# A change to a kernel

A Trainium2 kernel in Tile for eight cores. Each change is traced through the code before it is run; then its result is given, and at the end why.

## The inputs

From the reference program:

~~~python
kernel_name = 'mk_seq_preln_d2_jaxref_r8_5289cd'
~~~

The reference program's inputs, by name, type and shape, before any split over the cores:

~~~text
L0_attn_x: bfloat16 [8, 512, 256]
L0_attn_Wq: bfloat16 [256, 256]
L0_attn_bq: bfloat16 [256]
L0_attn_Wk: bfloat16 [256, 256]
L0_attn_bk: bfloat16 [256]
L0_attn_Wv: bfloat16 [256, 256]
L0_attn_bv: bfloat16 [256]
L0_attn_Wo: bfloat16 [256, 256]
L0_attn_bo: bfloat16 [256]
L0_ffn_Wr: bfloat16 [16, 256]
L0_ffn_bias: bfloat16 [16]
L0_ffn_Wg: bfloat16 [16, 256, 128]
L0_ffn_Wu: bfloat16 [16, 256, 128]
L0_ffn_Wd: bfloat16 [16, 128, 256]
L0_ffn_sWg: bfloat16 [256, 128]
L0_ffn_sWu: bfloat16 [256, 128]
L0_ffn_sWd: bfloat16 [128, 256]
L1_attn_W_attn: bfloat16 [256, 768]
L1_attn_b_attn: bfloat16 [768]
L1_attn_W_proj: bfloat16 [256, 256]
L1_attn_b_proj: bfloat16 [256]
L1_ffn_gate_weight: bfloat16 [32, 256]
L1_ffn_gate_up_proj: bfloat16 [32, 192, 256]
L1_ffn_down_proj: bfloat16 [32, 256, 96]
~~~

## The kernel

This version passes the check below.

~~~python
import numpy as np
import ml_dtypes
import concourse.bass as bass
import concourse.tile as tile
from concourse import mybir
BF = mybir.dt.bfloat16
HF = mybir.dt.float16
F32 = mybir.dt.float32
ALU = mybir.AluOpType
ACTF = mybir.ActivationFunctionType
AX = mybir.AxisListType
P = 128
D = 256
S = 512
H = 16
NCORES = 8
CH = 256
NCH = 2
HALL = [list(range(8))]
def input_shard_spec():
    c8 = ("core_a", "core_b", "hbm")
    return {
        "L0_attn_x": (c8, None, None),
        "L1_ffn_gate_up_proj": (c8, None, None),
        "L1_ffn_down_proj": (c8, None, None),
    }
NSUB = 14
ZMIN = 3e-4
FILL = 0.6
PM = 1.8
LATE = {"a01": 0.0, "m00": 0.05, "a10": 0.1, "m01": 0.1, "a11": 0.2, "m10": 0.3}
def _constants():
    hf = np.float16
    ident = np.eye(P, dtype=np.float32).astype(hf)
    sel = np.zeros((32, 4, P), np.float32)
    for m in range(4):
        for p in range(P):
            sel[(m * P + p) // 96, m, p] = 1.0
    identb = np.eye(P, dtype=np.float32).astype(ml_dtypes.bfloat16)
    tok = np.arange(S)
    posk = np.zeros((P, S), np.float32)
    poskd = np.zeros((P, S), np.float32)
    posq = np.zeros((4, P, S), np.float32)
    slopes = 2.0 ** (-0.5 * np.arange(1, H + 1))
    hi = slopes.astype(hf).astype(np.float64)
    lo = (slopes - hi).astype(hf).astype(np.float64)
    thr = [-(-(r + 1) * P // NSUB) for r in range(NSUB - 1)]
    loc = tok % P
    sub = sum((loc >= t).astype(np.int64) for t in thr)
    for j in range(4):
        b = 32 * j + 16
        posk[b + 0] = tok
        posk[b + 1] = tok
        posk[b + 2] = 1.0
        for r in range(NSUB - 1):
            poskd[b + 3 + r] = loc >= thr[r]
        for g in range(4):
            h = 4 * g + j
            posq[g, b + 0] = hi[h]
            posq[g, b + 1] = lo[h]
            posq[g, b + 2] = -slopes[h] * tok - (1.0 + 4.5 * slopes[h])
            for r in range(NSUB - 1):
                posq[g, b + 3 + r] = np.where(sub == r, -30000.0, 0.0)
    posq = np.ascontiguousarray(posq.transpose(1, 0, 2))
    posk2 = np.ascontiguousarray(np.stack([posk, poskd], axis=1))
    return ident, identb, posk2.astype(hf), posq.astype(hf), sel.astype(hf)
class K:
    pass
def kernel(tc, ins, outs):
    nc = tc.nc
    out = outs[0]
    x_in = ins["L0_attn_x"]
    ident_np, identb_np, posk_np, posq_np, sel_np = _constants()
    c_ident = nc.inline_tensor(ident_np, name="c_ident")
    c_identb = nc.inline_tensor(identb_np, name="c_identb")
    c_posk = nc.inline_tensor(posk_np, name="c_posk")
    c_sel = nc.inline_tensor(sel_np, name="c_sel")
    c_posq = nc.inline_tensor(posq_np, name="c_posq")
    scr = [[nc.dram_tensor(f"scr_{l}_{c}", [16 if l == 0 else 32, CH], HF) for c in range(NCH)] for l in range(2)]
    from contextlib import ExitStack, nullcontext
    with ExitStack() as es:
        cp = es.enter_context(tc.tile_pool(name="const", bufs=1))
        wk = es.enter_context(tc.tile_pool(name="work", bufs=3))
        bg = es.enter_context(tc.tile_pool(name="big", bufs=2))
        pt_pool = es.enter_context(tc.tile_pool(name="ptp", bufs=16))
        psp = es.enter_context(tc.psum_pool(name="ps", bufs=1))
        pvp = es.enter_context(tc.psum_pool(name="pvp", bufs=1))
        yp = es.enter_context(tc.psum_pool(name="yp", bufs=1))
        class PS:
            def tile(self, shape, dt, name, tag):
                return psp.tile(shape, dt, name=name, tag=tag, bufs=4 if tag == "mo" else 2)
        ps = PS()
        def const(shape, dt, name):
            return cp.tile(shape, dt, name=name, tag=name)
        xb = const([P, 4, D], BF, "xb")
        xv = x_in[0].rearrange("(t p) d -> p t d", p=P)
        nc.sync.dma_start(out=xb[:, 0:2, :], in_=xv[:, 0:2, :])
        def load_sq(name, ap, eng):
            t = const([P, 2, D], BF, name) if name not in ("wq0", "wk0") else wk.tile([P, 2, D], BF, name=name, tag="th")
            eng.dma_start(out=t[:], in_=ap.rearrange("(p k) n -> p k n", k=2))
            return t
        def row(name, ap, n, eng):
            t = const([1, n], BF, name)
            eng.dma_start(out=t[:], in_=ap.unsqueeze(0))
            return t
        def row_bc(name, ap, n, eng):
            t = const([P, n], BF, name)
            eng.dma_start(out=t[:], in_=ap.partition_broadcast(P))
            return t
        wk0 = load_sq("wk0", ins["L0_attn_Wk"][:, :], nc.scalar)
        wq0 = load_sq("wq0", ins["L0_attn_Wq"][:, :], nc.sync)
        ident = const([P, P], HF, "ident")
        nc.scalar.dma_start(out=ident[:], in_=c_ident[:, :])
        bq0 = row("bq0", ins["L0_attn_bq"][:], D, nc.sync)
        posk = const([P, 2, S], HF, "posk")
        posq = const([P, 4, S], HF, "posq")
        nc.sync.dma_start(out=posk[:], in_=c_posk[:, :, :])
        nc.sync.dma_start(out=posq[:, :, 0:CH], in_=c_posq[:, :, 0:CH])
        wv0 = load_sq("wv0", ins["L0_attn_Wv"][:, :], nc.sync)
        bv0 = row_bc("bv0", ins["L0_attn_bv"][:], D, nc.sync)
        nc.sync.dma_start(out=xb[:, 2:4, :], in_=xv[:, 2:4, :])
        nc.sync.dma_start(out=posq[:, :, CH:S], in_=c_posq[:, :, CH:S])
        gu = ins["L1_ffn_gate_up_proj"]
        prep = bg.tile([P, 4608], BF, name="prep", tag="big")
        gnat = prep[:, 0:1536].rearrange("p (a c h) -> p a c h", a=2, c=3)
        segs = []
        for i3 in range(3):
            f0 = i3 * P
            while f0 < (i3 + 1) * P:
                e = f0 // 96
                n = min((e + 1) * 96, (i3 + 1) * P) - f0
                segs.append((i3, f0 - i3 * P, e, f0 - e * 96, n))
                f0 += n
        identb = const([P, P], BF, "identb")
        nc.sync.dma_start(out=identb[:], in_=c_identb[:, :])
        for (i3, p0, e, i0, n) in segs:
            nc.sync.dma_start(out=gnat[p0:p0 + n, :, i3, :], in_=gu[e].rearrange("(two i) h -> i two h", two=2)[i0:i0 + n])
        dnat = prep[:, 1536:2304].rearrange("p (e k i) -> p e k i", e=4, k=2)
        nc.sync.dma_start(out=dnat, in_=ins["L1_ffn_down_proj"].rearrange("e (p k) i -> p e k i", k=2))
        bo0 = row_bc("bo0", ins["L0_attn_bo"][:], D, nc.sync)
        wo0 = load_sq("wo0", ins["L0_attn_Wo"][:, :], nc.sync)
        wr0n = const([16, D], BF, "wr0n")
        nc.sync.dma_start(out=wr0n[:], in_=ins["L0_ffn_Wr"][:, :])
        sel = const([32, 4, P], HF, "sel")
        nc.sync.dma_start(out=sel[:], in_=c_sel[:, :, :])
        rb0 = row_bc("rb0", ins["L0_ffn_bias"][:], 16, nc.sync)
        swg = const([P, 2, P], BF, "swg")
        nc.sync.dma_start(out=swg[:], in_=ins["L0_ffn_sWg"].rearrange("(p k) i -> p k i", k=2))
        swu = const([P, 2, P], BF, "swu")
        nc.sync.dma_start(out=swu[:], in_=ins["L0_ffn_sWu"].rearrange("(p k) i -> p k i", k=2))
        swd = const([P, D], BF, "swd")
        nc.sync.dma_start(out=swd[:], in_=ins["L0_ffn_sWd"][:, :])
        wg0 = const([P, 16, 2, P], BF, "wg0")
        wu0 = const([P, 16, 2, P], BF, "wu0")
        wd0 = const([P, 16, D], BF, "wd0")
        for a in range(0, 16, 4):
            nc.sync.dma_start(out=wg0[:, a:a + 4], in_=ins["L0_ffn_Wg"][a:a + 4].rearrange("e (p k) i -> p e k i", k=2))
            nc.sync.dma_start(out=wu0[:, a:a + 4], in_=ins["L0_ffn_Wu"][a:a + 4].rearrange("e (p k) i -> p e k i", k=2))
            nc.sync.dma_start(out=wd0[:, a:a + 4, :], in_=ins["L0_ffn_Wd"][a:a + 4].rearrange("e p h -> p e h"))
        wat = const([P, 2, 3 * D], BF, "wat")
        nc.sync.dma_start(out=wat[:], in_=ins["L1_attn_W_attn"].rearrange("(p k) n -> p k n", k=2))
        bat = row("bat", ins["L1_attn_b_attn"][:], 3 * D, nc.sync)
        bv1 = row_bc("bv1", ins["L1_attn_b_attn"][2 * D:3 * D], D, nc.sync)
        wo1 = load_sq("wo1", ins["L1_attn_W_proj"][:, :], nc.sync)
        bo1 = row_bc("bo1", ins["L1_attn_b_proj"][:], D, nc.sync)
        wr1n = const([32, D], BF, "wr1n")
        nc.sync.dma_start(out=wr1n[:], in_=ins["L1_ffn_gate_weight"][:, :])
        onesp = const([P, 1], BF, "onesp")
        nc.vector.memset(onesp[:], 1.0)
        ones1 = const([1, 1], BF, "ones1")
        nc.vector.memset(ones1[:], 1.0)
        shift1 = const([P, 1], F32, "shift1")
        nc.vector.memset(shift1[:], -2.0)
        mhalf = const([P, 2], F32, "mhalf")
        nc.vector.memset(mhalf[:], -0.5)
        def pad_weight(name, src, scale):
            t = wk.tile([P, 2, H, 32], BF, name=name, tag=name[:3], bufs=1)
            yield "V", 0.5
            nc.vector.memset(t[:].rearrange("p k h r -> p (k h r)").bitcast(F32), 0.0)
            for k in range(2):
                yield "V", 0.3
                nc.vector.tensor_scalar(out=t[:, k, :, 0:16], in0=src[:, k, :].rearrange("p (h r) -> p h r", r=16), scalar1=scale, scalar2=None, op0=ALU.mult)
            return t
        def pad_bias(name, src, scale):
            r = wk.tile([1, H, 32], BF, name=name + "_r", tag="brow", bufs=1)
            nc.vector.memset(r[:].rearrange("p h r -> p (h r)").bitcast(F32), 0.0)
            nc.vector.tensor_scalar(out=r[:, :, 0:16], in0=src.rearrange("p (h r) -> p h r", r=16), scalar1=scale, scalar2=None, op0=ALU.mult)
            yield "V", 0.5
            yield "T", 0.5, (("mo", 1),)
            pt = ps.tile([P, 4], F32, name="pb", tag="mo")
            for g in range(4):
                nc.tensor.matmul(pt[:, g:g + 1], lhsT=r[:, 4 * g:4 * g + 4, :], rhs=ones1[:], start=True, stop=True)
            t = const([P, 4], F32, name)
            yield "V", 0.2, (), ("mo",)
            nc.vector.tensor_copy(out=t[:], in_=pt[:])
            return t
        def transpose_small(name, src, e):
            t = const([P, 2, e], BF, name)
            yield "T", 0.3, (("mo", 1),)
            pt = ps.tile([P, 2, e], BF, name="tsm", tag="mo")
            for k in range(2):
                nc.tensor.transpose(pt[:, k, :], src[:, k::2], identb[0:e, 0:e])
            yield "V", 0.2, (), ("mo",)
            nc.vector.tensor_copy(out=t[:], in_=pt[:])
            return t
        L = [K(), K()]
        for l in range(2):
            c = L[l]
            c.l = l
            c.E = 16 if l == 0 else 32
            c.kT = const([P, 4, S], HF, f"kT{l}")
            c.kTd = const([P, 4, S], HF, "kTd") if l == 0 else c.kT
            c.va = const([P, 4, H, 17], HF, f"va{l}")
        qz = [const([P, 4, 4, CH], HF, f"qz{c}") for c in range(NCH)]
        def zero_qz(c):
            for g in range(4):
                nc.gpsimd.memset(qz[c][:, g].rearrange("p j n -> p (j n)").bitcast(F32), 0.0)
        zero_qz(0)
        xt = [const([P, D], F32, f"x{t}") for t in range(4)]
        zt = const([P, P], HF, "zt")
        nc.vector.memset(zt[:].bitcast(F32), 0.0)
        pvt = pvp.tile([P, H * 17 + P], F32, name="pvt", tag="pv")
        pvv = pvt[:, 0:H * 17].rearrange("p (h r) -> p h r", r=17)
        fl = pvt[:, H * 17:]
        def warm_up(n, start=False):
            for q in range(n):
                nc.tensor.matmul(fl, lhsT=zt[:, 0:P], rhs=zt[:, 0:P], start=start and q == 0, stop=True, skip_group_check=True)
        warm_up(48, True)
        def prep_attn(l, wk0=wk0, wq0=wq0):
            c = L[l]
            if l == 0:
                c.wq = yield from pad_weight("wqp0", wq0, 0.25)
                c.wk = yield from pad_weight("wkp0", wk0, 1.0)
                c.bq = yield from pad_bias("bqp0", bq0[:], 0.25)
                c.wv, c.bv, c.wo, c.bo = wv0[:], bv0, wo0, bo0
            else:
                c.wq = yield from pad_weight("wqp1", wat[:, :, 0:D], 0.25)
                c.wk = yield from pad_weight("wkp1", wat[:, :, D:2 * D], 1.0)
                c.bq = yield from pad_bias("bqp1", bat[:, 0:D], 0.25)
                c.wv, c.bv, c.wo, c.bo = wat[:, :, 2 * D:3 * D], bv1, wo1, bo1
            yield "V", 0.2
            nc.vector.memset(c.va[:, :, :, 16:17], 1.0)
        w1mine = prep[:, 2304:4608].rearrange("p (m n) -> p m n", m=3)
        w1 = const([P, NCORES, 3, 768], BF, "w1")
        def prep_moe1():
            for m in range(3):
                yield "T", 0.5, (("mo", 1),)
                pt = ps.tile([P, 2, 2, P], BF, name="wtp", tag="mo")
                for a in range(2):
                    for k in range(2):
                        nc.tensor.transpose(pt[:, a, k, :], gnat[:, a, m, k::2], identb[:])
                yield "A", 0.6, (), ("mo",)
                nc.scalar.activation(out=w1mine[:, m, 0:512], in_=pt[:].rearrange("p a k n -> p (a k n)"), func=ACTF.Copy)
                pk = wk.tile([P, 2, P], BF, name="pk", tag="pk")
                for (i3, p0, e, i0, n) in segs:
                    if i3 == m:
                        yield "V", 0.2
                        nc.vector.tensor_copy(out=pk[:, :, p0:p0 + n], in_=dnat[:, e, :, i0:i0 + n])
                yield "T", 0.3, (("mo", 1),)
                pt = ps.tile([P, 2, P], BF, name="wtp2", tag="mo")
                for k in range(2):
                    nc.tensor.transpose(pt[:, k, :], pk[:, k, :], identb[:])
                yield "V", 0.4, (), ("mo",)
                nc.vector.tensor_copy(out=w1mine[:, m, 512:768].rearrange("p (n k) -> p k n", k=2), in_=pt[:])
            yield "G", 0.5
            with tc.collective(replica_groups=HALL, shared_outs=[w1[:]], sems=1) as cc:
                (recv,) = cc.sems
                cc.remote_dma_broadcast_einops(w1[:].rearrange("p r m n -> p r (m n)"), w1mine.rearrange("p m n -> p (m n)"), remote_sem=recv, repeat="R p f -> S p R f")
                cc.wait_inc(recv, 16, acquire=[w1[:]])
        def layernorm(tag, srcs, pst):
            st = wk.tile([P, 2, 6], F32, name="st" + tag, tag="st" + tag[0])
            mv = wk.tile([P, 2, 2], F32, name="mv" + tag, tag="mv" + tag[0])
            rs = wk.tile([P, 2], F32, name="rs" + tag, tag="rs" + tag[0])
            xn = wk.tile([P, 2, D], HF, name="xn" + tag, tag="xn" + tag[0], bufs=1)
            xnT = wk.tile([P, 2, CH], HF, name="xnT" + tag, tag="xnT" + tag[0], bufs=2 if tag[0] == "m" else 1)
            for i in range(2):
                yield "V", 0.35
                nc.vector.bn_stats(out=st[:, i, :], in_=srcs[i])
                yield "V", 0.12
                nc.vector.bn_aggr(out=mv[:, i, :], in_=st[:, i, :])
            yield "V", 0.1
            nc.vector.tensor_scalar(out=rs[:], in0=mv[:, :, 1], scalar1=1e-5, scalar2=None, op0=ALU.add)
            yield "G", 0.2
            nc.gpsimd.tensor_tensor(out=rs[:], in0=rs[:], in1=mhalf[:], op=ALU.pow)
            for i in range(2):
                yield "V", 0.25
                nc.vector.tensor_scalar(out=xn[:, i, :], in0=srcs[i], scalar1=mv[:, i, 0:1], scalar2=rs[:, i:i + 1], op0=ALU.subtract, op1=ALU.mult)
            yield "T", 0.4, ((pst, 1),)
            pt = ps.tile([P, 2, CH], HF, name="xnp" + tag, tag=pst)
            for i in range(2):
                for k in range(2):
                    nc.tensor.transpose(pt[:, k, i * P:(i + 1) * P], xn[:, i, k::2], ident[:])
            yield "A", 0.5, (), (pst,)
            nc.scalar.copy(out=xnT[:], in_=pt[:])
            return xnT
        recs = const([P, 8, H], F32, "recs")
        def norm(pv, slot, pst):
            ctx = wk.tile([P, H, 16], HF, name="ctx", tag="ctx")
            yield "V", 0.12
            nc.vector.reciprocal(out=recs[:, slot, :], in_=pv[:, :, 16])
            yield "V", 0.4, (), (pst,)
            nc.vector.tensor_tensor(out=ctx[:], in0=pv[:, :, 0:16], in1=recs[:, slot, :].unsqueeze(2).broadcast_to([P, H, 16]), op=ALU.mult)
            return ctx
        def proj(c, t0, i, ctx):
            cT = wk.tile([P, 2, P], HF, name="cT", tag="cT")
            yield "T", 0.25, (("mo", 1),)
            pt = ps.tile([P, 2, P], HF, name="cTp", tag="mo")
            cf = ctx[:].rearrange("p h r -> p (h r)")
            for k in range(2):
                nc.tensor.transpose(pt[:, k, :], cf[:, k::2], ident[:])
            yield "A", 0.35, (), ("mo",)
            nc.scalar.copy(out=cT[:], in_=pt[:])
            yield "T", 0.25, (("mo", 1),)
            po = ps.tile([P, D], F32, name="po", tag="mo")
            for k in range(2):
                nc.tensor.matmul(po[:], lhsT=cT[:, k, :], rhs=c.wo[:, k, :], start=(k == 0), stop=(k == 1))
            yield "V", 0.35, (), ("mo",)
            nc.vector.tensor_tensor(out=xt[t0 + i][:], in0=po[:], in1=xt[t0 + i][:], op=ALU.add)
        def drain(gen):
            while True:
                try:
                    next(gen)
                except StopIteration as e:
                    return e.value
        def attn_max(l, ch):
            c = L[l]
            t0 = 2 * ch
            for i in range(2):
                nk = (t0 + i + 1) * P
                pv = pvv
                for h in range(H):
                    g, j = h // 4, h % 4
                    sp = ps.tile([P, 512], F32, name="scm", tag="ps")
                    nc.tensor.matmul(sp[:, 0:nk], lhsT=qz[ch][:, g, j, i * P:(i + 1) * P], rhs=c.kT[:, g, 0:nk], start=True, stop=True)
                    sc = wk.tile([P, 512], F32, name="scs", tag="qT", bufs=1)
                    nm = wk.tile([P, 1], F32, name="nm", tag="nm")
                    nc.vector.tensor_copy(out=sc[:, 0:nk], in_=sp[:, 0:nk])
                    nc.gpsimd.affine_select(out=sc[:, nk - P:nk], in_=sc[:, nk - P:nk], pattern=[[-1, P]], compare_op=ALU.is_ge, fill=-3e38, base=0, channel_multiplier=1)
                    nc.vector.tensor_reduce(out=nm[:], in_=sc[:, 0:nk], axis=AX.X, op=ALU.max, negate=True)
                    pq = pt_pool.tile([P, 512], HF, name="pq", tag="pT0")
                    nc.scalar.activation(out=pq[:, 0:nk], in_=sc[:, 0:nk], func=ACTF.Exp, bias=nm[:])
                    tp = ps.tile([P, 4, P], HF, name="tp", tag="mo")
                    for kt in range(t0 + i + 1):
                        nc.tensor.transpose(tp[:, kt, :], pq[:, kt * P:(kt + 1) * P], ident[:])
                    pT = pt_pool.tile([P, 4, P], HF, name="pTm", tag="pT0")
                    nc.scalar.copy(out=pT[:, 0:t0 + i + 1, :], in_=tp[:, 0:t0 + i + 1, :])
                    for kt in range(t0 + i + 1):
                        nc.tensor.matmul(pv[:, h, :], lhsT=pT[:, kt, :], rhs=c.va[:, kt, h, :], start=(kt == 0), stop=(kt == t0 + i))
                drain(proj(c, t0, i, drain(norm(pv, 4 * l + t0 + i, "pv"))))
        def qkv(l, ch, pst):
            c = L[l]
            t0 = 2 * ch
            q0 = ch * CH
            srcs = [xb[:, t0 + i, :] if l == 0 else xt[t0 + i][:] for i in range(2)]
            nm = f"{l}{ch}"
            cx = K()
            def ln():
                cx.xnT = yield from layernorm("a" + nm, srcs, pst)
                cx.qT = wk.tile([P, 4, CH], HF, name="qT", tag="qT", bufs=1)
            def qk(g, which):
                w = (c.wk, c.wq)[which]
                yield "T", 0.26 if l else 0.4, ((pst, 1),)
                pt = ps.tile([P, CH], F32, name="qk", tag=pst)
                for k in range(2):
                    nc.tensor.matmul(pt[:], lhsT=w[:, k, 4 * g:4 * g + 4, :], rhs=cx.xnT[:, k, :], start=(k == 0), stop=(k == 1 and l == 1))
                if l == 0:
                    nc.tensor.matmul(pt[:], lhsT=ident[:], rhs=posk[:, 0, q0:q0 + CH] if which == 0 else posq[:, g, q0:q0 + CH], start=False, stop=True)
                if which == 0:
                    o = c.kT[:, g, q0:q0 + CH]
                    if g % 2 == 0:
                        yield "A", 0.36, (), (pst,)
                        nc.scalar.activation(out=o, in_=pt[:], func=ACTF.Copy)
                    else:
                        yield "V", 0.36, (), (pst,)
                        nc.vector.tensor_copy(out=o, in_=pt[:])
                    if l == 0:
                        yield ("G", 0.6) if g and ch == 0 else ("V", 0.22)
                        (nc.gpsimd if g and ch == 0 else nc.vector).tensor_tensor(out=c.kTd[:, g, q0:q0 + CH], in0=o, in1=posk[:, 1, q0:q0 + CH], op=ALU.add)
                elif g % 2 == 1:
                    yield "A", 0.36, (), (pst,)
                    nc.scalar.activation(out=cx.qT[:, g, :], in_=pt[:], func=ACTF.Identity, bias=c.bq[:, g:g + 1])
                else:
                    yield "V", 0.36, (), (pst,)
                    nc.vector.tensor_scalar(out=cx.qT[:, g, :], in0=pt[:], scalar1=c.bq[:, g:g + 1], scalar2=None, op0=ALU.add)
            def spread(gs):
                for j in range(4):
                    r = slice(32 * j, 32 * j + 32)
                    yield "V", 0.2 if gs.stop - gs.start == 1 else 0.27
                    nc.vector.tensor_copy(out=qz[ch][r, gs, j, :], in_=cx.qT[r, gs])
            def v(i):
                yield "T", 0.26, ((pst, 1),)
                pt = ps.tile([P, D], F32, name="vp", tag=pst)
                for k in range(2):
                    nc.tensor.matmul(pt[:], lhsT=cx.xnT[:, k, i * P:(i + 1) * P], rhs=c.wv[:, k, :], start=(k == 0), stop=(k == 1))
                yield "V", 0.4, (), (pst,)
                nc.vector.tensor_tensor(out=c.va[:, t0 + i, :, 0:16], in0=pt[:].rearrange("p (h r) -> p h r", r=16), in1=c.bv[:].rearrange("p (h r) -> p h r", r=16), op=ALU.add)
            def res():
                for i in range(2):
                    yield "G", 0.6
                    nc.gpsimd.tensor_tensor(out=xt[t0 + i][:], in0=srcs[i], in1=c.bo[:], op=ALU.add)
            n = "q" + nm
            th = [(n + "ln", (), 0, ln())]
            for g in range(4):
                for w in range(2):
                    th.append((f"{n}{'kq'[w]}{g}", (n + "ln",), 1 + 0.1 * g + 0.01 * w, qk(g, w)))
                if g < 2:
                    th.append((f"{n}z{g}", (f"{n}q{g}",), 1 + 0.1 * g, spread(slice(g, g + 1))))
                if g == 3:
                    th.append((n + "z3", (n + "q2", n + "q3"), 1.3, spread(slice(2, 4))))
            for i in range(2):
                th.append((f"{n}v{i}", (n + "ln",), 1.15, v(i)))
            th.append((n + "r", (n + "ln",), 1.5, res()))
            return th
        def attn(l, ch, pst):
            c = L[l]
            t0 = 2 * ch
            pts = {}
            nm = f"{l}{ch}"
            cx = K()
            cx.pv = cx.pv1 = None
            cx.n0 = 0
            def pv_head(pv, i, h):
                for kt in range(t0 + i + 1):
                    kp = kt // 2
                    col = (kt % 2) * CH + i * P if (kp < ch or kt % 2 == 0) else CH
                    nc.tensor.matmul(pv[:, h, :], lhsT=pts[(kp, h)][:, col:col + P], rhs=c.va[:, kt, h, :], start=(kt == 0), stop=(kt == t0 + i))
            def score(g, j, kp):
                h = 4 * g + j
                diag = kp == ch
                k0 = kp * CH
                n = CH + P if diag else 2 * CH
                pst_ = "mo" if pst == "ps" and l==1 and h < 8 and (h * (ch + 1) + kp) % 2 == 1 else pst
                yield "T", (0.25 if diag else 0.26), ((pst_, 1),)
                sp = ps.tile([P, 512], F32, name="sc", tag=pst_)
                for a in range(2):
                    m = P if (diag and a == 1) else CH
                    for (w0, w1_, kk) in (((0, P, c.kTd), (P, CH, c.kT)) if (diag and a == 0 and l == 0) else ((0, m, c.kTd if diag else c.kT),)):
                        nc.tensor.matmul(sp[:, a * CH + w0:a * CH + w1_], lhsT=kk[:, g, k0 + a * P:k0 + (a + 1) * P], rhs=qz[ch][:, g, j, CH - m + w0:CH - m + w1_], start=True, stop=True)
                yield "A", (0.46 if diag else 0.56), (), (pst_,)
                pT = pt_pool.tile([P, n], HF, name="pT", tag=f"pT{int(diag)}")
                nc.scalar.activation(out=pT[:, 0:n], in_=sp[:, 0:n], func=ACTF.Exp, bias=(0.0 if l == 0 else shift1[:]))
                if diag:
                    yield "G", 0.38
                    w = pT[:].rearrange("p (a b) -> p a b", b=P)[:, 0::2, :]
                    nc.gpsimd.affine_select(out=w, in_=w, pattern=[[0, 2], [1, P]], compare_op=ALU.is_ge, fill=0.0, base=0, channel_multiplier=-1)
                pts[(kp, h)] = pT
            def pv0(h):
                yield "T", 0.035 * (t0 + 1), (lambda: () if cx.pv is not None else (("pv", 1),))
                if cx.pv is None:
                    cx.pv = pvv
                pv_head(cx.pv, 0, h)
            def tail0():
                ctx = yield from norm(cx.pv, 4 * l + t0, "pv")
                yield from proj(c, t0, 0, ctx)
            def tail1():
                for q in range(0, H, 4):
                    yield "T", 0.12 * (t0 + 2), (((pst, 1),) if q == 0 else ())
                    if q == 0:
                        pv1 = ps.tile([P, H, 17], F32, name="pv1", tag=pst)
                    for h in range(q, q + 4):
                        pv_head(pv1, 1, h)
                cx.ctx1 = yield from norm(pv1, 4 * l + t0 + 1, pst)
            def end1():
                yield from proj(c, t0, 1, cx.ctx1)
            n = "a" + nm
            q = "q" + nm
            th = []
            for g in range(4):
                for j in range(4):
                    h = 4 * g + j
                    z = f"{q}z{max(g, 3) if g >= 2 else g}"
                    for kp in range(ch + 1):
                        th.append((f"{n}s{kp}_{h}", (z, f"{q}k{g}") if kp == ch else (z,), 2 + 0.01 * h + 0.001 * kp, score(g, j, kp)))
                    th.append((f"{n}p{h}", tuple(f"{n}s{kp}_{h}" for kp in range(ch + 1)) + (f"{q}v0",), 1.9 + 0.001 * h, pv0(h)))
            every = tuple(f"{n}p{h}" for h in range(H)) + (q + "r",)
            th.append((n + "t0", every, 0.5, tail0()))
            th.append((n + "u1", every + (f"{q}v1",), 0.6, tail1()))
            th.append((n + "t1", (n + "u1",), 0.6, end1()))
            th.append((n, (n + "t0", n + "t1"), 0, iter(())))
            return th
        def router0(ch, lg):
            e = wk.tile([P, 2, 16], F32, name="re0", tag="re0")
            m8 = wk.tile([P, 2, 8], F32, name="rm0", tag="rm0")
            nm = wk.tile([P, 2], F32, name="rn0", tag="rn0")
            z = wk.tile([P, 2], F32, name="rz0", tag="rz0")
            s = wk.tile([P, 2], F32, name="rs0", tag="rs0")
            em = wk.tile([P, 2, 16], F32, name="rem0", tag="rem0")
            ce = wk.tile([P, 2, 16], HF, name="rce0", tag="rce0")
            yield "V", 0.15, (), ("mo",)
            nc.vector.tensor_tensor(out=e[:], in0=lg[:], in1=rb0[:].unsqueeze(1).broadcast_to([P, 2, 16]), op=ALU.add)
            for i in range(2):
                yield "V", 0.11
                nc.vector.max(out=m8[:, i, :], in_=e[:, i, :])
            yield "V", 0.11
            nc.vector.tensor_scalar(out=nm[:], in0=m8[:, :, 0], scalar1=-1.0, scalar2=None, op0=ALU.mult)
            ex = wk.tile([P, 2, 16], F32, name="rex0", tag="rex0")
            for i in range(2):
                yield "A", 0.27
                nc.scalar.activation(out=ex[:, i, :], in_=e[:, i, :], func=ACTF.Exp, bias=nm[:, i:i + 1], accum_out=z[:, i:i + 1])
                yield "V", 0.11
                nc.vector.scalar_tensor_tensor(out=em[:, i, :], in0=e[:, i, :], scalar=m8[:, i, 1:2], in1=ex[:, i, :], op0=ALU.is_ge, op1=ALU.mult, accum_out=s[:, i:i + 1])
            yield "V", 0.11
            nc.vector.scalar_tensor_tensor(out=s[:], in0=z[:], scalar=1e-9, in1=s[:], op0=ALU.mult, op1=ALU.add)
            yield "V", 0.11
            nc.vector.reciprocal(out=s[:], in_=s[:])
            for i in range(2):
                yield "V", 0.11
                nc.vector.tensor_scalar(out=ce[:, i, :], in0=em[:, i, :], scalar1=s[:, i:i + 1], scalar2=0.5, op0=ALU.mult, op1=ALU.mult)
            return ce
        zer8 = const([P, 8], F32, "zer8")
        nc.vector.memset(zer8[:], 0.0)
        def router1(ch, lg):
            def w(shape, n, dt=F32):
                return wk.tile(shape, dt, name="q" + n, tag="q" + n, bufs=1)
            m = w([P, 2], "m")
            e = w([P, 2, 32], "e")
            z = w([P, 2], "z")
            p8 = w([P, 2, 8], "p8")
            s8 = w([P, 2], "s8")
            cu = w([P, 2, 8], "cu")
            a = w([P, 2, 8], "a")
            v = w([P, 2, 8], "v")
            th = w([P, 2], "th")
            em = w([P, 2, 32], "em")
            ce = w([P, 2, 32], "ce", HF)
            yield "V", 0.11
            nc.vector.tensor_reduce(out=m[:], in_=lg[:], axis=AX.X, op=ALU.max, negate=True)
            for i in range(2):
                yield "A", 0.27
                nc.scalar.activation(out=e[:, i, :], in_=lg[:, i, :], func=ACTF.Exp, bias=m[:, i:i + 1], accum_out=z[:, i:i + 1])
            yield "V", 0.11, (), ("mo",)
            nc.vector.reciprocal(out=z[:], in_=z[:])
            yield "V", 0.11
            nc.vector.tensor_tensor(out=e[:], in0=e[:], in1=z[:].unsqueeze(2).broadcast_to([P, 2, 32]), op=ALU.mult)
            for i in range(2):
                yield "V", 0.11
                nc.vector.max(out=p8[:, i, :], in_=e[:, i, :])
            for i in range(2):
                yield "V", 0.11
                nc.vector.tensor_tensor_scan(out=cu[:, i, :], data0=p8[:, i, :], data1=zer8[:], initial=0.0, op0=ALU.add, op1=ALU.add)
            yield "V", 0.11
            nc.vector.tensor_scalar(out=s8[:], in0=cu[:, :, 7], scalar1=1e-12, scalar2=None, op0=ALU.max)
            yield "V", 0.11
            nc.vector.reciprocal(out=s8[:], in_=s8[:])
            yield "V", 0.11
            nc.vector.tensor_tensor(out=cu[:], in0=cu[:], in1=s8[:].unsqueeze(2).broadcast_to([P, 2, 8]), op=ALU.mult)
            yield "V", 0.11
            nc.vector.tensor_scalar(out=a[:], in0=cu[:], scalar1=0.8, scalar2=4.0, op0=ALU.is_ge, op1=ALU.mult)
            yield "V", 0.11
            nc.vector.tensor_copy(out=v[:, :, 0], in_=p8[:, :, 0])
            yield "V", 0.11
            nc.vector.tensor_tensor(out=v[:, :, 1:8], in0=p8[:, :, 1:8], in1=a[:, :, 0:7], op=ALU.add)
            yield "V", 0.11
            nc.vector.tensor_reduce(out=th[:], in_=v[:], axis=AX.X, op=ALU.min)
            for i in range(2):
                yield "V", 0.11
                nc.vector.scalar_tensor_tensor(out=em[:, i, :], in0=e[:, i, :], scalar=th[:, i:i + 1], in1=e[:, i, :], op0=ALU.is_ge, op1=ALU.mult, accum_out=s8[:, i:i + 1])
            yield "V", 0.11
            nc.vector.tensor_scalar(out=s8[:], in0=s8[:], scalar1=1e-12, scalar2=None, op0=ALU.max)
            yield "V", 0.11
            nc.vector.reciprocal(out=s8[:], in_=s8[:])
            for i in range(2):
                yield "V", 0.11
                nc.vector.tensor_scalar(out=ce[:, i, :], in0=em[:, i, :], scalar1=s8[:, i:i + 1], scalar2=0.5, op0=ALU.mult, op1=ALU.mult)
            return ce
        bclast = [None]
        def moe(l, ch, final=None, prev=()):
            c = L[l]
            t0 = 2 * ch
            E = c.E
            nm = f"m{l}{ch}"
            cx = K()
            cx.y = None
            cx.nd = 0
            nu = 16 if l == 0 else 24
            npe = 16 if (l, ch) == (0, 0) else 4
            groups = ([[-1]] if l == 0 else []) + [[m, m + 1] for m in range(0, nu, 2)]
            def chain():
                cx.xnT = yield from layernorm(nm, [xt[t0 + i][:] for i in range(2)], "mo")
            def route():
                yield "T", 0.3, (("mo", 1),)
                lg = ps.tile([P, 2, E], F32, name="lg", tag="mo")
                for i in range(2):
                    for k in range(2):
                        nc.tensor.matmul(lg[:, i, :], lhsT=cx.xnT[:, k, i * P:(i + 1) * P], rhs=c.wrT[:, k, :], start=(k == 0), stop=(k == 1))
                ce = yield from (router0 if l == 0 else router1)(ch, lg)
                cx.cT = cT = wk.tile([E, 2, P], HF, name="ceT", tag="ceT")
                yield "T", 0.25, (("mo", 1),)
                pt = ps.tile([E, 2, P], HF, name="ceTp", tag="mo")
                for i in range(2):
                    nc.tensor.transpose(pt[:, i, :], ce[:, i, :], ident[:])
                yield "V", 0.3, (), ("mo",)
                nc.vector.tensor_copy(out=cT[:], in_=pt[:])
                s = scr[l][ch]
                if npe < nu:
                    nc.sync.dma_start(out=s[:, :], in_=cT[:].rearrange("e a p -> e (a p)"))
                cx.bc = bc = bg.tile([P, nu, CH], HF, name="bc", tag="big")
                if l == 0:
                    for a in range(npe, 16, 4):
                        nc.sync.dma_start(out=bc[:, a:a + 4, :], in_=s[a:a + 4, :].partition_broadcast(P))
                else:
                    sv = s.rearrange("(g a) n -> a g n", a=4)
                    for qi, (i3, p0, e, i0, n) in enumerate(segs):
                        g0 = -(-(npe - i3) // 3)
                        bclast[0] = nc.sync.dma_start(out=bc[p0:p0 + n].rearrange("p (g c) h -> p g c h", c=3)[:, g0:, i3, :], in_=sv[e, g0:].partition_broadcast(n))
            def spread(m):
                yield "T", 0.26, (("mo", 1),)
                pt = ps.tile([P, 2, CH], F32, name="bcp", tag="mo")
                for mi in range(2):
                    nc.tensor.matmul(pt[:, mi, :], lhsT=(ident[0:16, m + mi:m + mi + 1].broadcast_to([16, P]) if l == 0 else sel[0:32, m + mi, :]), rhs=cx.cT[:].rearrange("e a p -> e (a p)"), start=True, stop=True)
                if npe > 4:
                    yield "V", 0.6, (), ("mo",)
                    nc.vector.tensor_copy(out=cx.bc[:, m:m + 2, :], in_=pt[:])
                else:
                    yield "A", 0.55, (), ("mo",)
                    nc.scalar.copy(out=cx.bc[:, m:m + 2, :], in_=pt[:])
            def dma_wait():
                yield "D", 6.0 if l == 0 else 8.0
            def group(gi, ms):
                n = len(ms)
                gt = "ps" if gi % 3 == 2 and (l == 1 and (ch or gi > 4) or (l, ch) == (0, 0) and gi > 4) else "mo"
                yield "T", 0.52, ((gt, 2),)
                gp = ps.tile([P, n, CH], F32, name="gp", tag=gt)
                up = ps.tile([P, n, CH], F32, name="up", tag=gt)
                wds = []
                for mi, m in enumerate(ms):
                    if mi:
                        yield "T", 0.52
                    if m < 0:
                        wg, wu, wd = swg[:], swu[:], swd[:]
                    elif l == 0:
                        wg, wu, wd = wg0[:, m], wu0[:, m], wd0[:, m]
                    else:
                        wm = w1[:, m // 3, m % 3]
                        wg = wm[:, 0:256].rearrange("p (k n) -> p k n", k=2)
                        wu = wm[:, 256:512].rearrange("p (k n) -> p k n", k=2)
                        wd = wm[:, 512:768]
                    wds.append(wd)
                    for pt, w in ((gp, wg), (up, wu)):
                        for k in range(2):
                            nc.tensor.matmul(pt[:, mi, :], lhsT=w[:, k, :], rhs=cx.xnT[:, k, :], start=(k == 0), stop=(k == 1))
                silu = (l, ch) == (1, 1)
                early = gi == 0 and prev
                yield "A", 0.15 + 0.2 * n, (("th", 1),)
                th = wk.tile([P, n, CH], HF, name="th", tag="th")
                nc.scalar.activation(out=th[:], in_=gp[:], func=ACTF.Silu if silu else ACTF.Tanh, scale=1.0 if silu else 0.5)
                yield "V", 0.1 + 0.27 * n, (("c1", 1),), ((gt,) if not silu else (gt, gt)), True
                c1 = wk.tile([P, n, CH], HF, name="c1", tag="c1", bufs=2)
                if ms[0] < 0:
                    nc.vector.tensor_scalar(out=c1[:], in0=up[:], scalar1=0.5, scalar2=None, op0=ALU.mult)
                elif silu:
                    nc.vector.scalar_tensor_tensor(out=c1[:], in0=up[:], scalar=2.0, in1=cx.bc[:, ms[0]:ms[0] + n, :], op0=ALU.mult, op1=ALU.mult)
                else:
                    nc.vector.tensor_tensor(out=c1[:], in0=up[:], in1=cx.bc[:, ms[0]:ms[0] + n, :], op=ALU.mult)
                if silu:
                    a1 = th
                else:
                    yield "V", 0.1 + 0.27 * n, (("a1", 1),), ("th", gt)
                    a1 = wk.tile([P, n, CH], HF, name="a1", tag="a1", bufs=3)
                    nc.vector.scalar_tensor_tensor(out=a1[:], in0=th[:], scalar=1.0, in1=gp[:], op0=ALU.add, op1=ALU.mult)
                ht = "hx" if early else "hh"
                hh = wk.tile([P, n, CH], HF, name="hh", tag=ht, bufs=1 if early else 3)
                dve = silu or gi % 3 == 1 or gi == len(groups) - 1
                yield "V" if dve else "G", 0.36 if dve else 1.1, ((ht, 1),), ("th" if silu else "a1", "c1")
                (nc.vector if dve else nc.gpsimd).tensor_tensor(out=hh[:], in0=a1[:], in1=c1[:], op=ALU.mult)
                yield "T", 0.24 * n, (lambda: () if cx.y else (("y", 1),)), (ht,)
                if cx.y is None:
                    cx.y = yp.tile([P, 2, D], F32, name="y", tag="y")
                for mi in range(n):
                    for i in range(2):
                        nc.tensor.matmul(cx.y[:, i, :], lhsT=hh[:, mi, i * P:(i + 1) * P], rhs=wds[mi], start=(cx.nd == 0 and mi == 0 and i == 0), stop=(cx.nd == len(groups) - 1 and mi == n - 1), skip_group_check=True)
                cx.nd += 1
            def finish():
                for i in range(2):
                    yield "V", 0.4, (), (("y",) if i else ())
                    nc.vector.tensor_tensor(out=(xt[t0 + i][:] if final is None else final[:, i, :]), in0=cx.y[:, i, :], in1=xt[t0 + i][:], op=ALU.add)
            th = [(nm + "ln", (), 0, chain()), (nm + "rt", (nm + "ln",), 0, route())]
            for m in range(0, npe, 2):
                th.append((f"{nm}b{m}", (nm + "rt",), 0.1 if m < 4 else 3.9 + 0.001 * m / 2, spread(m)))
            th.append((nm + "d", (nm + "rt",), 0.1, dma_wait()))
            for gi, ms in enumerate(groups):
                w = nm + "ln" if ms[0] < 0 else f"{nm}b{ms[0]}" if ms[0] < npe else nm + "d"
                th.append((f"{nm}g{gi}", (w,) + (prev if gi else ()), (1.8 if (l, ch) == (0, 1) else 4) + 0.001 * gi, group(gi, ms)))
            th.append((nm, tuple(f"{nm}g{gi}" for gi in range(len(groups))), 0.2, finish()))
            return th
        ov = out[:, :, :].rearrange("r (t p) d -> p r t d", p=P)
        fin = [const([P, 2, D], BF, f"fin{c}") for c in range(NCH)]
        xall = nc.dram_tensor("xall", [NCORES, P, 4 * D], BF)
        def share_x():
            with tc.collective(replica_groups=HALL, shared_outs=[xall[:, :, :]], sems=1) as cc:
                inc = cc.remote_dma_broadcast_einops(xall[:, :, :], xb[:].rearrange("p t d -> p (t d)"), remote_sem=cc.sems[0], repeat="R p f -> S R p f")
                cc.wait_inc(cc.sems[0], inc, acquire=[xall[:, :, :]])
        flag = const([1, 1], mybir.dt.int32, "flag")
        def share_flag():
            ok = wk.tile([P, 8 * H], F32, name="ok", tag="th")
            cnt = wk.tile([P, 1], F32, name="cnt", tag="cnt", bufs=1)
            cnh = wk.tile([P, 1], BF, name="cnh", tag="cnh", bufs=1)
            mine = wk.tile([1, 16], F32, name="mine", tag="fmine", bufs=1)
            every = wk.tile([1, NCORES, 16], F32, name="every", tag="fevery", bufs=1)
            bad = wk.tile([1, 1], F32, name="bad", tag="fbad", bufs=1)
            rf = recs[:].rearrange("p a h -> p (a h)")
            yield "V", 0.15
            nc.vector.tensor_scalar(out=ok[:], in0=rf, scalar1=1.0 / ZMIN, scalar2=None, op0=ALU.is_le)
            yield "V", 0.2
            nc.vector.scalar_tensor_tensor(out=ok[:], in0=rf, scalar=0.0, in1=ok[:], op0=ALU.is_gt, op1=ALU.mult, accum_out=cnt[:])
            yield "V", 0.1
            nc.vector.tensor_copy(out=cnh[:], in_=cnt[:])
            yield "T", 0.1, (("ps", 1),)
            pt = ps.tile([1, 1], F32, name="fl", tag="ps")
            nc.tensor.matmul(pt[:], lhsT=cnh[:], rhs=onesp[:], start=True, stop=True)
            yield "V", 0.2, (), ("ps",)
            nc.vector.memset(mine[:], 0.0)
            nc.vector.tensor_copy(out=mine[:, 0:1], in_=pt[:])
            yield "G", 0.5
            with tc.collective(replica_groups=HALL, shared_outs=[every[:]], sems=1) as cc:
                cc.remote_dma_broadcast_einops(every[:], mine[:], remote_sem=cc.sems[0], repeat="R p f -> S p R f")
                cc.wait_inc(cc.sems[0], 16, acquire=[every[:]])
            flagged.append((bad, every))
        flagged = []
        def read_flag():
            bad, every = flagged[0]
            nc.vector.tensor_reduce(out=bad[:], in_=every[:, :, 0], axis=AX.X, op=ALU.min)
            nc.vector.tensor_scalar(out=flag[:], in0=bad[:], scalar1=P * 8 * H - 0.5, scalar2=None, op0=ALU.is_lt)
        def recompute_all():
            for a in range(0, 16, 4):
                nc.sync.dma_start(out=wg0[:, a:a + 4], in_=ins["L0_ffn_Wg"][a:a + 4].rearrange("e (p k) i -> p e k i", k=2))
                nc.sync.dma_start(out=wu0[:, a:a + 4], in_=ins["L0_ffn_Wu"][a:a + 4].rearrange("e (p k) i -> p e k i", k=2))
            with tc.For_i(0, NCORES, 1) as b:
                nc.sync.dma_start(out=xb[:].rearrange("p t d -> p (t d)"), in_=xall[bass.ds(b, 1), :, :].rearrange("o p f -> (o p) f"))
                for l in range(2):
                    if l == 0:
                        drain(prep_attn(0, load_sq("wk0", ins["L0_attn_Wk"][:, :], nc.sync), load_sq("wq0", ins["L0_attn_Wq"][:, :], nc.sync)))
                    else:
                        drain(prep_attn(1))
                    for ch in range(NCH):
                        for th in qkv(l, ch, "ps"):
                            drain(th[3])
                        attn_max(l, ch)
                    for ch in range(NCH):
                        for th in moe(l, ch, fin[ch] if l == 1 else None):
                            drain(th[3])
                for ch in range(NCH):
                    nc.sync.dma_start(out=out[bass.ds(b, 1), ch * CH:(ch + 1) * CH, :].rearrange("o (t p) d -> p (o t) d", p=P), in_=fin[ch][:])
        def send(ch):
            evt = (wg0 if ch == 0 else wu0)[:].rearrange("p e k i -> p (e k i)").rearrange("p (t r d) -> p t r d", t=2, r=NCORES)
            with tc.collective(replica_groups=HALL, shared_outs=[evt[:, 0], evt[:, 1]], sems=2) as cc:
                for i in range(2):
                    cc.remote_dma_broadcast_einops(evt[:, i], fin[ch][:, i], remote_sem=cc.sems[i], repeat="R p f -> S p R f")
                for i in range(2):
                    cc.wait_inc(cc.sems[i], 16, acquire=[evt[:, i]])
                    if ch == 0:
                        d = nc.sync.dma_start(out=ov[:, :, i, :], in_=evt[:, i])
                    else:
                        d = (nc.sync if i == 0 else nc.scalar).dma_start(out=ov[:, :, 2 + i, :], in_=evt[:, i])
                    tc.declare_no_dep(d.ins, group="outw", reason="disjoint rows of the output")
                    tc.add_to_no_dep_group("outw", d.ins)
        drain(prep_attn(0))
        for th in qkv(0, 0, "mo"):
            drain(th[3])
        L[0].wrT = drain(transpose_small("wrT0", wr0n, 16))
        def prep1():
            yield from prep_attn(1)
            L[1].wrT = yield from transpose_small("wrT1", wr1n, 32)
        def call(fn, eng="G", dur=0.3):
            yield eng, dur
            fn()
        def later(dt):
            yield "D", dt
        def zero1():
            for g in range(4):
                yield "V", 0.6
                nc.vector.memset(qz[1][:, g].rearrange("p j n -> p (j n)").bitcast(F32), 0.0)
        class Thread:
            def __init__(self, name, deps, prio, gen):
                self.name, self.deps, self.prio, self.gen = name, deps, prio, gen
                self.t, self.seg, self.eng, self.held = None, None, None, {}
        depth = {"mo": 4, "ps": 2, "y": 1, "pv": 1, "th": 3, "a1": 3, "c1": 2, "hh": 3, "hx": 1}
        rel = {k: [] for k in depth}
        free = {}
        done = {"start": 0.0}
        done.update({f"q00{x}": 0.0 for x in ("ln", "k0", "k1", "k2", "k3", "q0", "q1", "q2", "q3", "z0", "z1", "z3", "v0", "v1", "r")})
        def announce(th):
            try:
                th.seg = next(th.gen)
                return True
            except StopIteration:
                done[th.name] = th.t
                return False
        def slot_time(th):
            acq = th.seg[2] if len(th.seg) > 2 else ()
            if callable(acq):
                acq = acq()
            t = 0.0
            for tag, n in acq:
                r = rel[tag]
                for q in range(n):
                    k = len(r) + q - depth[tag]
                    if k >= 0:
                        if r[k] is None:
                            return None, acq
                        t = max(t, r[k])
            return t, acq
        def run(specs):
            todo = [Thread(*sp) for sp in specs]
            live = []
            while todo or live:
                more = True
                while more:
                    more = False
                    for th in list(todo):
                        if all(d in done for d in th.deps):
                            todo.remove(th)
                            th.t = max([done[d] for d in th.deps] + [0.0])
                            if announce(th):
                                live.append(th)
                            else:
                                more = True
                best = None
                for th in live:
                    ts, acq = slot_time(th)
                    if ts is None:
                        continue
                    e = th.seg[0]
                    r, w = th.was if len(th.seg) > 4 else (th.t, th.eng)
                    lat = 0.0 if w == e else (0.3 if w == "T" else 0.2 if e != "T" else 0.3)
                    t = max(r + lat, ts + 0.1, free.get(e, 0.0) if e != "D" else 0.0)
                    key = (t + (0.0 if th.prio < 1 else LATE.get(th.name[:3], 0.1)), th.prio)
                    if best is None or key < best[0]:
                        best = (key, t, th, acq)
                _, t, th, acq = best
                e, d = th.seg[0], th.seg[1]
                for tag, n in acq:
                    for _ in range(n):
                        th.held.setdefault(tag, []).append(len(rel[tag]))
                        rel[tag].append(None)
                back = th.seg[3] if len(th.seg) > 3 else ()
                th.was = (th.t, th.eng)
                th.t = max(th.t, t + d) if len(th.seg) > 4 else t + d
                th.eng = e
                if e == "T" and t - free.get("T", t) > 0.25:
                    warm_up(int((t - free["T"] - 0.1) * FILL / 0.07))
                if e != "D":
                    free[e] = t + d
                for tag in back:
                    rel[tag][th.held[tag].pop(-1 if len(th.seg) > 4 else 0) if tag not in ("y", "pv") else -1] = t + d
                if not announce(th):
                    live.remove(th)
        def after(ev, specs):
            return [(n, tuple(d) + (ev if isinstance(ev, tuple) else (ev,)), p, g) for n, d, p, g in specs]
        specs = attn(0, 0, "mo")
        specs += [("zero1", (), 0.9, zero1())] + after("zero1", [(n, d, p + 2.2, g) for n, d, p, g in qkv(0, 1, "mo")])
        specs += [("pm", ("q01z3",), PM, prep_moe1()), ("sx", ("pm",), 1.8, call(share_x))]
        specs += after(("a00u1", "q01r"), attn(0, 1, "ps")) + [("p1", ("a00",), 2.5, prep1())]
        specs += after("a00", moe(0, 0))
        specs += after(("m00", "q01r", "p1"), qkv(1, 0, "ps")) + after(("m00", "a01u1"), attn(1, 0, "ps"))
        specs += after("a01", moe(0, 1, None, ("m00",)))
        specs += after(("m01", "q10r"), qkv(1, 1, "ps")) + after(("m01", "a10u1"), attn(1, 1, "ps"))
        specs += after("a10", moe(1, 0, fin[0], ("m01",)))
        specs += after("a11", moe(1, 1, fin[1], ("m10",)))
        specs += [("sf", ("a11",), 5, share_flag()), ("m10l", ("m10", "m11rt"), 5, later(6.0)), ("s0", ("m10l",), 5, call(lambda: send(0)))]
        ET = mybir.EngineType
        with tc.manual_schedule(engines={ET.PE, ET.Activation, ET.DVE}):
            run(specs)
        send(1)
        read_flag()
        again = nc.values_load(flag[0:1, 0:1], min_val=0, max_val=1, skip_runtime_bounds_check_because="only compared with zero")
        with tc.If(again != 0):
            recompute_all()
~~~

## The check

Each version is built for the chip and then run in the instruction-level simulator with its race detector on. The run must end, and the outputs must be finite and agree with the reference within bounds. A version can fail by a data race, a semaphore race, a deadlock, NaN or inf, wrong values, a read of memory that it has not written, or a refusal by the build. The simulator fills memory that was never written with NaN and refuses most reads of bytes that still belong to an earlier tile. Tile gives a tile its slot at its first write; tiles of one tag take their slots in the order in which the code first writes them, while other ready work may be reordered; a deadlock over slots is found when the kernel is built.

## Change 1, to the kernel above

~~~diff
--- before.py
+++ after.py
@@ -27,8 +27,7 @@
 NSUB = 14
 ZMIN = 3e-4
 FILL = 0.6
-PM = 1.8
-LATE = {"a01": 0.0, "m00": 0.05, "a10": 0.1, "m01": 0.1, "a11": 0.2, "m10": 0.3}
+LATE = {"a01": 0.0, "m00": 0.1, "a10": 0.1, "m01": 0.1, "a11": 0.15, "m10": 0.3}
 def _constants():
     hf = np.float16
     ident = np.eye(P, dtype=np.float32).astype(hf)
@@ -849,8 +848,8 @@
             return [(n, tuple(d) + (ev if isinstance(ev, tuple) else (ev,)), p, g) for n, d, p, g in specs]
         specs = attn(0, 0, "mo")
         specs += [("zero1", (), 0.9, zero1())] + after("zero1", [(n, d, p + 2.2, g) for n, d, p, g in qkv(0, 1, "mo")])
-        specs += [("pm", ("q01z3",), PM, prep_moe1()), ("sx", ("pm",), 1.8, call(share_x))]
-        specs += after(("a00u1", "q01r"), attn(0, 1, "ps")) + [("p1", ("a00",), 2.5, prep1())]
+        specs += [("pm", ("zero1",), 1.95, prep_moe1()), ("sx", ("pm",), 1.8, call(share_x))]
+        specs += after(("a00u1", "q01r"), attn(0, 1, "ps")) + [("p1", ("a00",) + tuple(f"q01{x}{g}" for x in "kq" for g in range(4)), 2.5, prep1())]
         specs += after("a00", moe(0, 0))
         specs += after(("m00", "q01r", "p1"), qkv(1, 0, "ps")) + after(("m00", "a01u1"), attn(1, 0, "ps"))
         specs += after("a01", moe(0, 1, None, ("m00",)))
~~~

### Trace

**Step 1. The diff in order.**
- Constants: `PM` is deleted. In `LATE`, `m00` goes from 0.05 to 0.1 and `a11` from 0.2 to 0.15. The emission order chosen in `run` can move.
- Specs: `pm` now waits for `zero1` instead of `q01z3`, at priority 1.95. It touches PSUM tag `mo`, tags `pk` and `big` (`prep`), `w1`, and one semaphore.
- `p1` gains the eight names `q01k0..3` and `q01q0..3`. It touches tags `wqp`, `wkp` and `brow`, each with one slot.

**Step 2. Names.** `PM` was used only in the replaced `specs` line. `qkv` builds names with `f"{n}{'kq'[w]}{g}"` and `n = "q" + nm`, so layer 0, chunk 1 gives `q01k0`…`q01q3`. All eight exist. `zero1` is a listed thread with no dependencies. Can the graph cycle? `p1` waits on `a00` and q01; q01 waits on `zero1`; q10 waits on `p1`. No edge runs back.

**Step 3. Single-slot weights.** `pad_weight` uses `tag=name[:3], bufs=1`, so `wqp1` takes the slot of `wqp0`. Could its memset be emitted on DVE ahead of a q01 matmul that still reads `wqp0`? With DVE and PE held in emission order, that would wait for ever if the matmul, or PE work ahead of it, needs DVE work behind the memset. `run` admits `p1` only when `all(d in done for d in th.deps)`, and `done` is set when a generator ends. All four K and four Q projections are therefore emitted first. The same list covers `wkp0`, and `bqp0` lives in `const`. The hazard is closed by the added tuple.

**Step 4. Early `pm` and `mo`.** Each of its three trips takes one `mo` bank, evacuates on ACT, takes another, and evacuates on DVE. Both releases are listed: `(), ("mo",)`. Could the planner run out, with `best` None? While holding a bank, `pm` asks for no other tag, and `slot_time` refuses a fifth `mo` until a release is known. In a00, `tail1` also holds one bank without a further request until `norm` frees it. Some holder can therefore always advance.

**Step 5. `pk` and `prep`.** Trips m=0, 1, 2 write three `pk` tiles, and `wk` has `bufs=3`. Each is filled by the segments with `i3 == m`, whose lengths sum to 128 columns, before its transpose. `gnat`, `dnat` and `identb` come from DMAs issued before `run`; they need no compute result, so an early PE wait is only a stall. The semaphores for these reads come from Tile.

**Step 6. `big`, two slots.** The order is `prep`, m00's `bc`, m01's `bc`. While m00's `bc` holds the other slot, the third needs every reader of `prep` to finish first. m01's route follows a01, well after a `pm` admitted at `zero1`; at 1.95 it precedes the scores at 2 on a tie. m10's `bc` needs m00 finished, and q10 depends on `m00`.

**Step 7. Other one-slot tiles.** `qT` of q10 must follow the `spread` reads of q01, and `xnTa` of q10 must follow `q01v0/v1`. Nothing names these as dependencies: q10 waits for `m00`, `q01r` and `p1`. Can a spread at 3.5 stay unemitted that long? The m00 groups have priority 4, and the new 0.1 equals the q01 default, so on equal times q01 wins. Formerly m00 had an edge of 0.05. Seventeen groups must end first. This is a timing argument, but the change strengthens it.

**Step 8. Attention tiles.** `pT1` has 16 slots for 16 heads; a01 waits on `a00u1`, a10 on `a01u1`, and a11 on `a10u1`. The `pv` region is guarded by `rel["pv"]`. The `a11` value of 0.15 only shifts it against the other live threads, such as m10 (0.3).

**Step 9. Collective.** The send follows all `w1mine` writes, and `sx` still depends on `pm`, so all cores run the same order: w1, then xall. Could the Pool wait precede an `affine_select` that the PE transposes need? Emission order is a valid order, since the selects needed earlier are emitted earlier. `w1` has no earlier reader. `xb` is only read by then, and its 2:4 load is an ordinary tracked write.

**Step 10. Weighing.** No access loses an order. The riskiest new placement is `pm` within a00, closed by the `mo` accounting; `p1` is closed by the new dependencies. The remaining doubt is the implicit order in Step 7. The forecast is a pass.

Verdict before the run: it passes the check (chance of passing: 88 in 100).

### Result

The version passed the check.

## Why change 1 passed

A near version deadlocked:

~~~text
concourse.bass_interp.DeadlockException: Deadlock detected!
Tile wqp1_675 (needed by I-727, InstMemset from kernel.py::178) is waiting for a slot of tag 'wqp' of pool 'work' (bufs=1); all of that tag's slots are held by wqp0_269.
If the tiles on a line above must be live at the same time, raise bufs= for their tag or give some of them another tag.
Core 0, ins I-736, InstTensorScalarPtr from kernel.py::181 deadlocked waiting for instruction I-727, InstMemset from kernel.py::178 to complete in instruction I-736
Core 0, ins I-739, InstTensorScalarPtr from kernel.py::181 deadlocked waiting for instruction I-727, InstMemset from kernel.py::178 to complete in instruction I-739
[cut]
~~~

From that version to this one:

~~~diff
--- before.py
+++ after.py
@@ -850,5 +850,5 @@
         specs += [("zero1", (), 0.9, zero1())] + after("zero1", [(n, d, p + 2.2, g) for n, d, p, g in qkv(0, 1, "mo")])
         specs += [("pm", ("zero1",), 1.95, prep_moe1()), ("sx", ("pm",), 1.8, call(share_x))]
-        specs += after(("a00u1", "q01r"), attn(0, 1, "ps")) + [("p1", ("a00",), 2.5, prep1())]
+        specs += after(("a00u1", "q01r"), attn(0, 1, "ps")) + [("p1", ("a00",) + tuple(f"q01{x}{g}" for x in "kq" for g in range(4)), 2.5, prep1())]
         specs += after("a00", moe(0, 0))
         specs += after(("m00", "q01r", "p1"), qkv(1, 0, "ps")) + after(("m00", "a01u1"), attn(1, 0, "ps"))
~~~

The easiest place to break is the slot of tag `wqp`. `pad_weight` allocates with `tag=name[:3], bufs=1`, so `wqp1` cannot be written until every reader of `wqp0` has finished. PE, ACT and DVE sit under `tc.manual_schedule`, and the code's planner `run` chooses the order.

With only `("a00",)` as dependency, `p1` at 2.5 outranks the q01 Q projections at 3.21 to 3.51 when the first entry of `key` is equal. The near version's message shows the outcome: the memset of `wqp1_675` waits for a slot held by `wqp0_269`, and the tensor_scalar writes after it wait too. The q00 projections are drained before `run`, so the only readers of `wqp0` that can stand behind it are the q01 Q matmuls; the cut message does not name them.

The added tuple `q01k0..3` and `q01q0..3` closes this. `run` admits a thread only when `all(d in done for d in th.deps)`, and `done` is set after the generator's last segment, so all eight projections precede both padded weights. The rule comes from the code and the message.

The kernel before the change also had `("a00",)` alone. There only planned timing protected it, with `pm` held until `q01z3`. Likely the earlier `pm` delayed q01; which edit tipped it is not run.

On a chip. No chip run of this version is shown, and a pass in the simulator leaves that open.

The trace in hindsight. Step 3 decided it: it described the near version's failure and the line that closes it.

Step 7 is false in "Seventeen groups must end first": `groups` is `[[-1]]` plus pairs over `range(0, nu, 2)` with `nu` 16, so 1 + 8 = 9 groups, covering 17 experts. Step 9's "the Pool wait" cannot be `cc.wait_inc`: without `block_collective=True` it executes nothing and itself holds no engine; it makes later uses of the `acquire=` buffers wait.

The pass settles Step 7's open order of the q01 spreads before q10 for this schedule only, since no dependency names it. Step 4's and Step 6's slot orders also built. No step rested on left-out lines.

To carry over. When a planner's priorities or start conditions change and a tag has one slot, list every reader of the old tile and check that the thread writing the new one names them as dependencies, since an order that came from timing can flip.
